# A change to a kernel

A Trainium2 kernel in raw Bass. Each change is traced through the code before it is run; then its result is given, and at the end why.

## The inputs

The reference program's inputs, by name, type and shape:

~~~text
x: float32 [2, 2048, 512]
ctx_2048: float32 [2, 128, 1024]
mask_S_fk1: float32 [2048]
mask_S_fk0: float32 [2048]
L0_xattn_Wq: float32 [512, 1024]
L0_xattn_Wk: float32 [1024, 1024]
L0_xattn_Wv: float32 [1024, 1024]
L0_xattn_Wo: float32 [1024, 512]
L0_xattn_bo: float32 [512]
L0_xattn_token_indices_A: int32 [2]
L0_xattn_token_indices_B: int32 [2]
L1_xattn_Wq: float32 [512, 1024]
L1_xattn_Wk: float32 [1024, 1024]
L1_xattn_Wv: float32 [1024, 1024]
L1_xattn_Wo: float32 [1024, 512]
L1_xattn_bo: float32 [512]
L1_xattn_token_indices_A: int32 [2]
L1_xattn_token_indices_B: int32 [2]
~~~

## The kernel

This version passes the check below.

~~~python
from contextlib import ExitStack
import concourse.bass as bass
from concourse import mybir
F32 = mybir.dt.float32
F32R = mybir.dt.float32r
I32 = mybir.dt.int32
ALU = mybir.AluOpType
ACT = mybir.ActivationFunctionType
AX_X = mybir.AxisListType.X
P = 128
LAYERS = 2
SUPPRESS = 20.0
def two_cross_attentions(nc, xT, ctxT, masks, Wk, Wv, Wq, Wo, bo, idx, yT):
    C, ROWS = xT.shape
    CT, BT = ctxT.shape
    HW = masks.shape[1]
    INNER = Wk.shape[2]
    B = ROWS // HW
    T = BT // B
    NI = idx.shape[1] // (2 * LAYERS)
    D = 64
    H = INNER // D
    PAIRS = H // 2
    Q = 512
    NCH = ROWS // Q
    CPB = HW // Q
    TOTAL = LAYERS * NCH
    XT = C // P
    KTL = CT // P
    NB = Q // P
    SCALE = float(D) ** -0.5
    SUP = 64
    MRW = 96
    AHEAD = 2
    NORM = 5
    assert T == P and PAIRS == 8 and XT == 4 and NB == 4 and NCH == 8 and B == 2
    km_d = nc.dram_tensor("km_d", (LAYERS * B, P, H * T), F32, kind="Internal").ap()
    kt_d = nc.dram_tensor("kt_d", (LAYERS * B, P, H * T), F32, kind="Internal").ap()
    v_d = nc.dram_tensor("v_d", (LAYERS * B, T, INNER), F32, kind="Internal").ap()
    sup_d = nc.dram_tensor("sup_d", (4, HW), F32, kind="Internal").ap()
    x1_d = nc.dram_tensor("x1_d", (C, ROWS), F32, kind="Internal").ap()
    with ExitStack() as ctx:
        def sb(name, shape, dt):
            return ctx.enter_context(nc.sbuf_tensor(name, shape, dt))
        def sem(name):
            return ctx.enter_context(nc.semaphore(name))
        wq_hi = sb("wq_hi", [P, PAIRS, XT, P], F32R)
        wq_lo = sb("wq_lo", [P, PAIRS, XT, P], F32R)
        wo_hi = sb("wo_hi", [P, 2, XT, 4, P], F32R)
        wo_lo = sb("wo_lo", [P, 2, XT, 4, P], F32R)
        km = sb("km", [P, H, T], F32R)
        kt = sb("kt", [P, H, T], F32R)
        v = sb("v", [P, INNER], F32)
        x_f = sb("x_f", [P, XT, Q], F32)
        x_hi = sb("x_hi", [P, XT, Q], F32R)
        x_lo = sb("x_lo", [P, XT, Q], F32R)
        qe = sb("qe", [P, 2, 2, Q], F32R)
        qt = sb("qt", [P, 2, 2, Q], F32R)
        probs = sb("probs", [P, 4, 2, Q], F32)
        o_f = sb("o_f", [P, 4, Q], F32)
        o_hi = sb("o_hi", [P, 8, Q], F32R)
        o_lo = sb("o_lo", [P, 8, Q], F32R)
        res = sb("res", [P, XT, Q], F32)
        w_st = sb("w_st", [P, 2, 4, P], F32)
        rec = sb("rec", [P, Q], F32)
        rec_hi = sb("rec_hi", [P, Q], F32R)
        rec_lo = sb("rec_lo", [P, Q], F32R)
        sup_c = sb("sup_c", [P, Q], F32R)
        mneg = sb("mneg", [P, 2, NB, 32], F32)
        ident = sb("ident", [P, P], F32)
        rsel = sb("rsel", [P, 4, P], F32R)
        ssel = sb("ssel", [P, 2, 32], F32)
        bo_s = sb("bo_s", [P, LAYERS, XT], F32)
        c_f = x_f[:, :, :].rearrange("p a (b n) -> p (a b) n", n=BT)
        c_hi = x_hi[:, :, :].rearrange("p a (b n) -> p (a b) n", n=BT)
        c_lo = x_lo[:, :, :].rearrange("p a (b n) -> p (a b) n", n=BT)
        stage = [res[:, 0:2, :], res[:, 2:4, :], o_f[:, 0:2, :], o_f[:, 2:4, :]]
        stage = [s.rearrange("p a b -> p (a b)") for s in stage]
        s_hi = [o_hi[:, 2 * i:2 * i + 2, :].rearrange("p a b -> p (a b)") for i in range(4)]
        s_lo = [o_lo[:, 2 * i:2 * i + 2, :].rearrange("p a b -> p (a b)") for i in range(4)]
        k_hi = qt[:, :, :, :].rearrange("p a b n -> p (a b n)")
        k_lo = qe[:, :, :, :].rearrange("p a b n -> p (a b n)")
        v_s = probs[:, 0:2, :, :].rearrange("p b n c -> p b (n c)")
        tok = rec
        ind = probs[:, 2, :, :].rearrange("p a n -> p (a n)")
        ind_a, ind_b, ind_n = (ind[:, i * T:(i + 1) * T] for i in range(3))
        idx_f = ind[:, 3 * T:3 * T + 2 * LAYERS * NI]
        idx_w = ind[:, 3 * T + 32:3 * T + 32 + 2 * LAYERS * NI]
        row_s = ind[:, 3 * T + 64:3 * T + 128]
        ints = probs[:, 3, 0, :].bitcast(I32)
        ext = sup_c[:, :].rearrange("p (l a t) -> p l a t", l=LAYERS, a=2)
        MR = 2 * HW // P
        m_f, m_hi, m_lo = w_st[0:MR, 0, 0, :], rec_hi[0:MR, 0:P], rec_lo[0:MR, 0:P]
        banks = [ctx.enter_context(nc.psum_tensor(f"bank{i}", [P, 512], F32)) for i in range(8)]
        q_ps, bc_ps, out_ps = banks[0], banks[2], banks[3]
        lg_ps = [banks[4], banks[5]]
        mx_ps = [banks[1], lg_ps[1]]
        pv_ps, sum_ps = banks[6], banks[7]
        c_in = sem("c_in")
        c_split = sem("c_split")
        w_in = [sem(f"w_in{i}") for i in range(4)]
        w_hi_done = sem("w_hi_done")
        w_lo_done = sem("w_lo_done")
        w_used = sem("w_used")
        k_hi_done = sem("k_hi_done")
        k_lo_done = sem("k_lo_done")
        k_out = sem("k_out")
        v_done = sem("v_done")
        v_out = sem("v_out")
        consts = sem("consts")
        pool_c = sem("pool_c")
        small_in = sem("small_in")
        sup_out = sem("sup_out")
        ext_out = sem("ext_out")
        x_in = sem("x_in")
        x_hi_done = sem("x_hi_done")
        x_lo_done = sem("x_lo_done")
        sup_in = sem("sup_in")
        km_in = [sem(f"km_in{i}") for i in range(2)]
        kt_in = [sem(f"kt_in{i}") for i in range(2)]
        v_in = [sem(f"v_in{i}") for i in range(2)]
        q_done = sem("q_done")
        qhi_done = sem("qhi_done")
        qlo_done = sem("qlo_done")
        qdup_done = sem("qdup_done")
        mz_done = sem("mz_done")
        mx_done = sem("mx_done")
        mred_done = sem("mred_done")
        mt_done = sem("mt_done")
        mrow_done = sem("mrow_done")
        lg_done = sem("lg_done")
        p_done = sem("p_done")
        pv_done = sem("pv_done")
        sum_done = sem("sum_done")
        oun_done = sem("oun_done")
        rec_raw = sem("rec_raw")
        rec_h = sem("rec_h")
        rec_done = sem("rec_done")
        bc_done = sem("bc_done")
        on_done = sem("on_done")
        oh_done = sem("oh_done")
        o_done = sem("o_done")
        out_done = sem("out_done")
        res_done = sem("res_done")
        r_in = [sem(f"r_in{i}") for i in range(XT)]
        y_out = [sem(f"y_out{i}") for i in range(XT)]
        sl_in = [sem("wq_sl_in"), sem("wo_sl_in")]
        sl_hi = [sem("wq_sl_hi"), sem("wo_sl_hi")]
        sl_lo = [sem("wq_sl_lo"), sem("wo_sl_lo")]
        block = ctx.enter_context(nc.Block())
        W_TILES = 2 * KTL
        KV = LAYERS * W_TILES
        K_STORES = 3 * 2 * B
        EXTRA = 8
        BIAS_STEPS = 4
        DVE_CONSTS = BIAS_STEPS + 5 + 8 + 24 + LAYERS * (2 * (1 + 2 * NI) + 2 + 4)
        POOL_CONSTS = 10
        def need(eng, s, count):
            if not isinstance(count, int) or count > 0:
                eng.wait_ge(s, count)
        def pair(g, s, off):
            i = s + off
            dg, i = i // PAIRS, i % PAIRS
            c = g + dg
            if isinstance(c, int) and not 0 <= c < TOTAL:
                return None
            return c * PAIRS + i, c, i
        def chunks(eng, step):
            for s in (6, 7):
                step(-1, s, 0)
            for layer in range(LAYERS):
                g0 = layer * NCH
                alone = range(2) if layer == 0 else range(g0, g0 + 1)
                for g in alone:
                    for s in range(PAIRS):
                        step(g, s, layer)
                with eng.Fori(alone[-1] + 1, g0 + NCH - 1) as g:
                    for s in range(PAIRS):
                        step(g, s, layer)
                for s in range(PAIRS):
                    step(g0 + NCH - 1, s, layer)
            for s in range(PAIRS):
                step(TOTAL, s, LAYERS - 1)
        def layer_of(g, layer):
            return g // NCH if isinstance(g, int) else layer
        @block.sync
        def _(sp):
            sp.dma_start(c_f, ctxT.rearrange("(k p) n -> p k n", p=P)).then_inc(c_in, 16)
            def w_load(w, l):
                need(sp, w_lo_done, l * W_TILES + w - 3)
                kk = w % KTL
                src = (Wk if w < KTL else Wv)[l, kk * P:(kk + 1) * P, :]
                sp.dma_start(stage[w % 4], src).then_inc(w_in[w % 4], 16)
            def layer_loads(l, first):
                for w in range(W_TILES):
                    w_load(w, l)
                    if w == 1 and first:
                        sp.dma_start(m_f, masks.rearrange("a (r n) -> (a r) n", n=P)).then_inc(small_in, 16)
                        sp.dma_start(ints[:, 0:2 * LAYERS * NI],
                                     idx.partition_broadcast(P)).then_inc(small_in, 16)
                        sp.dma_start(bo_s[:, :, :], bo.rearrange("p (l t) -> p l t", t=XT)).then_inc(small_in, 16)
                    if w == W_TILES - 4:
                        need(sp, k_hi_done, 4 * (l + 1))
                        need(sp, k_lo_done, 4 * (l + 1))
                        for part, dst, row in ((k_hi, km_d, 0), (k_lo, kt_d, 0), (k_hi, kt_d, D)):
                            src = part.bitcast(F32).rearrange("p (m b t) -> p m b t", m=PAIRS, b=B)
                            for b in range(B):
                                rows = dst[l * B + b, row:row + D, :].rearrange("d (m h t) -> d m h t", h=2, t=T)
                                for h in range(2):
                                    sp.dma_start(rows[:, :, h, :], src[h * D:(h + 1) * D, :, b, :]).then_inc(k_out, 16)
            layer_loads(0, True)
            layer_loads(1, False)
            for j in range(8):
                need(sp, w_lo_done, KV + j - 3)
                if j < 4:
                    src, dst = Wq[0, j * P:(j + 1) * P, :], stage[j % 4]
                else:
                    src = Wo[0, (j - 4) * 2 * P:(j - 3) * 2 * P, :].rearrange("(a p) n -> p a n", p=P)
                    dst = stage[j % 4].rearrange("p (a n) -> p a n", a=2)
                sp.dma_start(dst, src).then_inc(w_in[j % 4], 16)
            sp.wait_ge(consts, BIAS_STEPS)
            for i, part in enumerate((m_hi, m_lo)):
                for a in range(2):
                    sp.dma_start(sup_d[2 * a + i, :].rearrange("(r n) -> r n", n=P),
                                 part[a * MR // 2:(a + 1) * MR // 2, :].bitcast(F32)).then_inc(sup_out, 16)
            def index(value):
                return value if isinstance(value, int) else sp.snap(value)
            def load_x(c, layer):
                need(sp, x_lo_done, XT * c)
                src = xT if layer == 0 else x1_d
                if layer:
                    for t in range(XT):
                        sp.wait_ge(y_out[t], 16 * (c - NCH + 1))
                col = (c - layer * NCH) * Q
                sp.dma_start(x_f[:, :, :], src[:, bass.ds(col, Q)].rearrange("(t p) n -> p t n", p=P)).then_inc(x_in, 16)
            def load_sup(c):
                at = index(c % CPB)
                need(sp, mz_done, 2 * PAIRS * c)
                sp.dma_start(sup_c[SUP:SUP + 4, :].bitcast(F32), sup_d[:, bass.ds(at * Q, Q)]).then_inc(sup_in, 16)
            def load_k(c, half):
                lb = index(c // CPB)
                need(sp, lg_done, 2 * (PAIRS * (c - 1) + 4 * (half + 1)))
                hs = slice(half * 8 * T, (half + 1) * 8 * T)
                dst = km[:, half * 8:half * 8 + 8, :].rearrange("p h t -> p (h t)").bitcast(F32)
                if isinstance(c, int) and c == 0:
                    sp.dma_start(dst[SUP:P, :], km_d[lb, SUP:P, hs]).then_inc(km_in[half], 16)
                else:
                    sp.dma_start(dst[SUP:SUP + 4, :], km_d[lb, SUP:SUP + 4, hs]).then_inc(km_in[half], 16)
                sp.dma_start(dst[0:D, :], km_d[lb, 0:D, hs]).then_inc(km_in[half], 16)
                sp.dma_start(kt[:, half * 8:half * 8 + 8, :].rearrange("p h t -> p (h t)").bitcast(F32),
                             kt_d[lb, :, hs]).then_inc(kt_in[half], 16)
            def load_v(c, half):
                lb = index(c // CPB)
                need(sp, pv_done, PAIRS * (c - 1) + 4 * (half + 1))
                cs = slice(half * 512, (half + 1) * 512)
                sp.dma_start(v[:, cs], v_d[lb, :, cs]).then_inc(v_in[half], 16)
            def load_res(c, t, layer):
                need(sp, y_out[t], 16 * c)
                src = xT if layer == 0 else x1_d
                sp.dma_start(res[:, t, :], src[t * P:(t + 1) * P, bass.ds((c - layer * NCH + 1) * Q - Q, Q)]).then_inc(r_in[t], 16)
            sp.wait_ge(c_split, 4)
            load_x(0, 0)
            sp.wait_ge(k_out, 16 * K_STORES * LAYERS)
            sp.wait_ge(ext_out, 16 * LAYERS * B)
            load_k(0, 0)
            load_k(0, 1)
            sp.wait_ge(v_out, 16 * B * LAYERS)
            load_v(0, 0)
            load_v(0, 1)
            sp.wait_ge(sup_out, 16 * 4)
            sp.wait_ge(pool_c, POOL_CONSTS)
            load_sup(0)
            sp.wait_ge(w_lo_done, KV + EXTRA)
            def step(g, s, layer):
                inside = not isinstance(g, int)
                nxt = inside or g + 1 < TOTAL
                here = inside or 0 <= g < TOTAL
                before = inside or g >= 1
                if here and nxt:
                    if s == 0:
                        load_x(g + 1, layer_of(g + 1, layer))
                    if s == 5:
                        load_sup(g + 1)
                    if s == 4:
                        load_k(g + 1, 0)
                    if s == 5:
                        load_v(g + 1, 0)
                if here and before:
                    if s == 0:
                        load_k(g, 1)
                    if s == 1:
                        load_v(g, 1)
                if before and s == 0:
                    load_res(g - 1, XT - 1, layer_of(g - 1, layer))
                if here and s >= 5:
                    load_res(g, s - 5, layer_of(g, layer))
                if here and isinstance(g, int):
                    if g == NCH - 1:
                        need(sp, sl_lo[0], s)
                        sp.dma_start(w_st[:, 0, :, :], Wq[1, :, s * P:(s + 1) * P].rearrange("(k p) n -> p k n", p=P))\
                          .then_inc(sl_in[0], 16)
                    if g == NCH:
                        need(sp, sl_lo[1], s)
                        hf, t = s // 4, s % 4
                        src = Wo[1, hf * 4 * P:(hf + 1) * 4 * P, t * P:(t + 1) * P]
                        sp.dma_start(w_st[:, 1, :, :], src.rearrange("(k p) n -> p k n", p=P)).then_inc(sl_in[1], 16)
                if before and s >= 4:
                    t, c, lc = s - 4, g - 1, layer_of(g - 1, layer)
                    dst = yT if lc == LAYERS - 1 else x1_d
                    sp.wait_ge(res_done, PAIRS * c + s + 1)
                    sp.dma_start(dst[t * P:(t + 1) * P, bass.ds((c - lc * NCH + 1) * Q - Q, Q)], res[:, t, :]).then_inc(y_out[t], 16)
            chunks(sp, step)
            for t in range(XT):
                sp.wait_ge(y_out[t], 16 * TOTAL)
        @block.tensor
        def _(pe):
            pe.wait_ge(c_split, 4)
            for l in range(LAYERS):
                for w in range(W_TILES):
                    n, kk, sl = l * W_TILES + w, w % KTL, w % 4
                    pe.wait_ge(w_lo_done, n + 1)
                    parts = ((s_hi[sl], c_hi), (s_lo[sl], c_hi), (s_hi[sl], c_lo))
                    if w < KTL:
                        if w == 0 and l:
                            pe.wait_ge(k_lo_done, 4 * l)
                        for m in range(PAIRS):
                            for i, (wt, cx) in enumerate(parts):
                                mm = pe.matmul(banks[m // 2][:, (m % 2) * BT:(m % 2 + 1) * BT],
                                               wt[:, m * P:(m + 1) * P], cx[:, kk, :],
                                               start=(kk == 0 and i == 0 and m % 2 == 0),
                                               stop=(kk == KTL - 1 and i == 2), skip_group_check=True)
                    else:
                        if w == KTL and l:
                            pe.wait_ge(v_done, 4 * l)
                        for b in range(B):
                            for nh in range(2):
                                for i, (wt, cx) in enumerate(parts):
                                    mm = pe.matmul(banks[4 + 2 * b + nh][:, :], cx[:, kk, b * T:(b + 1) * T],
                                                   wt[:, nh * 512:(nh + 1) * 512],
                                                   start=(kk == 0 and i == 0), stop=(kk == KTL - 1 and i == 2))
                    mm.then_inc(w_used, 1)
            pe.wait_ge(k_lo_done, 4 * LAYERS)
            pe.wait_ge(v_done, 4 * LAYERS)
            pe.wait_ge(w_lo_done, KV + EXTRA)
            pe.wait_ge(consts, DVE_CONSTS)
            pe.wait_ge(pool_c, POOL_CONSTS)
            def logits(k, c, i):
                if i % 4 == 0:
                    pe.wait_ge(kt_in[i // 4], 16 * (c + 1))
                pe.wait_ge(qdup_done, k + 1)
                for h in range(2):
                    pe.wait_ge(qlo_done, 2 * k + h + 1)
                    pe.wait_ge(mrow_done, 2 * k + h + 1)
                    need(pe, p_done, 2 * k + h - 1)
                    hd = 2 * i + h
                    pe.matmul(lg_ps[h][:, :], km[:, hd, :], qe[:, i % 2, h, :], start=True, stop=False)
                    pe.matmul(lg_ps[h][:, :], kt[:, hd, :], qt[:, i % 2, h, :], start=False, stop=True)\
                      .then_inc(lg_done, 1)
            def spread(k, c, i):
                if i % 4 == 0:
                    pe.wait_ge(rec_done, 2 * c + i // 4 + 1)
                need(pe, on_done, k)
                pe.matmul(bc_ps[:, :], rsel[:, i % 4, :], rec_hi[:, :], start=True, stop=False)
                pe.matmul(bc_ps[:, :], rsel[:, i % 4, :], rec_lo[:, :], start=False, stop=True).then_inc(bc_done, 1)
            def maxima(k, c, i, h):
                if i % 4 == 0 and h == 0:
                    pe.wait_ge(km_in[i // 4], 32 * (c + 1))
                if h == 0:
                    pe.wait_ge(mz_done, 2 * k + 2)
                    need(pe, mrow_done, 2 * k)
                else:
                    need(pe, p_done, 2 * k)
                pe.wait_ge(qhi_done, 2 * k + h + 1)
                for n in range(NB):
                    mm = pe.matmul(mx_ps[h][:, n * T:(n + 1) * T], qe[:, i % 2, h, n * P:(n + 1) * P],
                                   km[:, 2 * i + h, :], start=True, stop=True)
                mm.then_inc(mx_done, 1)
            def turn_maxima(k, c, i):
                pe.wait_ge(mred_done, 2 * k + 2)
                for n in range(NB):
                    mm = pe.transpose(mx_ps[0][0:32, n * P:(n + 1) * P], mneg[:, i % 2, n, :], ident[:, :])
                mm.then_inc(mt_done, 1)
            def probs_v(k, c, i):
                if i % 4 == 0:
                    pe.wait_ge(v_in[i // 4], 16 * (c + 1))
                pe.wait_ge(p_done, 2 * k + 2)
                need(pe, oun_done, k)
                for h in range(2):
                    hd = 2 * i + h
                    mm = pe.matmul(pv_ps[h * D:(h + 1) * D, :], v[:, hd * D:(hd + 1) * D], probs[:, i % 4, h, :],
                                   start=True, stop=True)
                mm.then_inc(pv_done, 1)
            def denominators(k, c, i):
                rnd = (i // 2) % 2
                if rnd == 0:
                    need(pe, rec_raw, 2 * c + i // 4)
                for j in range(4):
                    mm = pe.matmul(sum_ps[32 * j:32 * j + 32, :], ssel[:, rnd, :], probs[:, (i - 1 + j // 2) % 4, j % 2, :],
                                   start=(rnd == 0), stop=(rnd == 1), skip_group_check=True)
                mm.then_inc(sum_done, 1)
            def project_q(k, c, i):
                if i == 0:
                    pe.wait_ge(x_hi_done, XT * (c + 1))
                if isinstance(c, int) and c == NCH:
                    pe.wait_ge(sl_lo[0], i + 1)
                need(pe, qhi_done, 2 * k)
                need(pe, qlo_done, 2 * k)
                n = 0
                for wt, xx in ((wq_hi, x_hi), (wq_lo, x_hi), (wq_hi, x_lo)):
                    if i == 0 and xx is x_lo:
                        pe.wait_ge(x_lo_done, XT * (c + 1))
                    for t in range(XT):
                        mm = pe.matmul(q_ps[:, :], wt[:, i, t, :], xx[:, t, :], start=(n == 0), stop=(n == 3 * XT - 1))
                        n += 1
                mm.then_inc(q_done, 1)
            def project_out(k, c, i, lc):
                hf, t = i // 4, i % 4
                if lc:
                    pe.wait_ge(sl_lo[1], i + 1)
                need(pe, res_done, k)
                for kk in range(4):
                    if t == 0:
                        pe.wait_ge(o_done, PAIRS * c + 4 * hf + kk + 1)
                    for n, (wt, oo) in enumerate(((wo_hi, o_hi), (wo_lo, o_hi), (wo_hi, o_lo))):
                        mm = pe.matmul(out_ps[:, :], wt[:, hf, t, kk, :], oo[:, 4 * hf + kk, :],
                                       start=(kk == 0 and n == 0), stop=(kk == 3 and n == 2))
                mm.then_inc(out_done, 1)
            def step(g, s, layer):
                now, ahead, far = pair(g, s, 0), pair(g, s, 1), pair(g, s, AHEAD)
                last, norm, unit = pair(g, s, -1), pair(g, s, -NORM), pair(g, s, -PAIRS)
                if now:
                    logits(*now)
                if last:
                    probs_v(*last)
                    if last[2] % 2:
                        denominators(*last)
                if ahead:
                    maxima(*ahead, 0)
                    maxima(*ahead, 1)
                if norm:
                    spread(*norm)
                if unit:
                    project_out(*unit, layer_of(unit[1], layer))
                if ahead:
                    turn_maxima(*ahead)
                if far:
                    project_q(*far)
            chunks(pe, step)
        @block.scalar
        def _(act):
            act.wait_ge(c_in, 16)
            nc.scalar.copy(c_hi[:, 0:4, :], c_f[:, 0:4, :]).then_inc(c_split, 1)
            nc.scalar.copy(c_hi[:, 4:8, :], c_f[:, 4:8, :]).then_inc(c_split, 1)
            for n in range(KV + EXTRA):
                l, w, sl = n // W_TILES, n % W_TILES, n % 4
                act.wait_ge(w_in[sl], 16 * (n // 4 + 1))
                if n < KV:
                    need(act, w_used, n - 3)
                    nc.scalar.copy(s_hi[sl], stage[sl]).then_inc(w_hi_done, 1)
                else:
                    j = n - KV
                    if j < 4:
                        dst = wq_hi[:, :, j, :]
                        src = stage[sl].rearrange("p (m c) -> p m c", c=P)
                    else:
                        dst = wo_hi[:, (j - 4) // 2, :, 2 * (j % 2):2 * (j % 2) + 2, :]
                        src = stage[sl].rearrange("p (a t c) -> p t a c", a=2, c=P)
                    nc.scalar.copy(dst, src).then_inc(w_hi_done, 1)
                if n < KV and w == KTL + 1:
                    act.wait_ge(w_used, l * W_TILES + KTL)
                    if l:
                        act.wait_ge(k_out, 16 * K_STORES * l)
                    for m in range(4):
                        nc.scalar.mul(k_hi[:, m * 512:(m + 1) * 512], banks[m][:, :], SCALE).then_inc(k_hi_done, 1)
                if n in (W_TILES + 1, KV + 1):
                    lv = n // W_TILES - 1
                    act.wait_ge(w_used, (lv + 1) * W_TILES)
                    if lv:
                        act.wait_ge(v_out, 16 * B * lv)
                    for m in range(4):
                        nc.scalar.copy(v_s[:, m // 2, (m % 2) * 512:(m % 2 + 1) * 512], banks[4 + m][:, :]).then_inc(v_done, 1)
                    act.wait_ge(v_done, 4 * (lv + 1))
                    for b in range(B):
                        act.dma_start(v_d[lv * B + b, :, :], v_s[:, b, :]).then_inc(v_out, 16)
            act.wait_ge(k_out, 16 * K_STORES * LAYERS)
            act.wait_ge(v_out, 16 * B * LAYERS)
            act.wait_ge(w_used, KV)
            act.wait_ge(w_lo_done, KV + EXTRA)
            def q_hi(k, c, i):
                act.wait_ge(q_done, k + 1)
                for h in range(2):
                    need(act, lg_done, 2 * k + h - 3)
                    nc.scalar.copy(qe[0:D, i % 2, h, :], q_ps[h * D:(h + 1) * D, :]).then_inc(qhi_done, 1)
            def exps(k, c, i):
                need(act, sum_done, PAIRS // 2 * c + i // 2 - 1)
                for h in range(2):
                    act.wait_ge(lg_done, 2 * k + h + 1)
                    nc.scalar.activation(probs[:, i % 4, h, :], lg_ps[h][:, :], ACT.Exp).then_inc(p_done, 1)
            def copy_o(k, c, i):
                act.wait_ge(pv_done, k + 1)
                need(act, o_done, k - 3)
                nc.scalar.copy(o_f[:, i % 4, :], pv_ps[:, :]).then_inc(oun_done, 1)
            def max_rows(k, c, i):
                act.wait_ge(mt_done, k + 1)
                for h in range(2):
                    nc.scalar.copy(qe[MRW:P, i % 2, h, :], mx_ps[0][0:32, :]).then_inc(mrow_done, 1)
            def split_x(c):
                act.wait_ge(x_in, 16 * (c + 1))
                need(act, q_done, PAIRS * c)
                for t in range(XT):
                    nc.scalar.copy(x_hi[:, t, :], x_f[:, t, :]).then_inc(x_hi_done, 1)
            def slice_hi(which, n, dst, s_used, used):
                act.wait_ge(sl_in[which], 16 * (n + 1))
                act.wait_ge(s_used, used)
                nc.scalar.copy(dst, w_st[:, which, :, :]).then_inc(sl_hi[which], 1)
            split_x(0)
            def step(g, s, layer):
                now, ahead, last = pair(g, s, 0), pair(g, s, 1), pair(g, s, -1)
                if ahead:
                    q_hi(*ahead)
                if now:
                    exps(*now)
                if s == 6 and (not isinstance(g, int) or 0 <= g < TOTAL - 1):
                    split_x(g + 1)
                if ahead:
                    max_rows(*ahead)
                if last:
                    copy_o(*last)
                if isinstance(g, int) and g == NCH - 1:
                    slice_hi(0, s, wq_hi[:, s, :, :], q_done, PAIRS * g + s + 1)
                if isinstance(g, int) and g == NCH:
                    for n in ([s - 1] if s else []) + ([s] if s == PAIRS - 1 else []):
                        slice_hi(1, n, wo_hi[:, n // 4, n % 4, :, :], out_done, PAIRS * (g - 1) + n + 1)
            chunks(act, step)
        @block.vector
        def _(dve):
            chain = [0]
            def link(ins):
                chain[0] += 1
                ins.then_inc(consts, 1)
                dve.wait_ge(consts, chain[0])
            dve.wait_ge(c_split, 2)
            for i in range(2):
                nc.vector.tensor_tensor(c_lo[:, 4 * i:4 * i + 4, :], c_f[:, 4 * i:4 * i + 4, :],
                                        c_hi[:, 4 * i:4 * i + 4, :], ALU.subtract).then_inc(c_split, 1)
            def bias_rows():
                dve.wait_ge(small_in, 16 * 3)
                rows = m_f
                link(nc.vector.tensor_scalar(rows, rows, -1.0, 1.0, ALU.mult, ALU.add))
                link(nc.vector.tensor_scalar(rows, rows, -SUPPRESS / 2, None, ALU.mult))
                link(nc.vector.tensor_copy(m_hi, rows))
                link(nc.vector.tensor_tensor(m_lo, rows, m_hi, ALU.subtract))
            def const_tables():
                dve.wait_ge(pool_c, 2)
                link(nc.vector.tensor_copy(idx_f, ints[:, 0:2 * LAYERS * NI]))
                link(nc.vector.tensor_copy(tok[:, 0:T], ints[:, 64:64 + T]))
                link(nc.vector.tensor_copy(row_s[:, 0:1], ints[:, 32:33]))
                link(nc.vector.tensor_scalar(idx_w, idx_f, float(T), None, ALU.add))
                link(nc.vector.tensor_scalar(ident[:, :], tok[:, 0:P], row_s[:, 0:1], None, ALU.is_equal))
                def is_row(dst, lo, hi):
                    link(nc.vector.tensor_scalar(dst, row_s[:, 0:1], float(lo), None, ALU.is_ge))
                    link(nc.vector.scalar_tensor_tensor(out=dst, in0=row_s[:, 0:1], scalar=float(hi), in1=dst,
                                                        op0=ALU.is_lt, op1=ALU.mult))
                for n, lo in enumerate((SUP, SUP + 2)):
                    is_row(row_s[:, 1 + n:2 + n], lo, lo + 2)
                for h in range(2):
                    is_row(row_s[:, 3 + h:4 + h], MRW + h, MRW + h + 1)
                for n in range(4):
                    for h in range(2):
                        r = 32 * (2 * (n % 2) + h) + n // 2
                        c0 = 5 + 2 * n + h
                        is_row(row_s[:, c0:c0 + 1], r, r + 1)
                        link(nc.vector.tensor_scalar(rsel[:, n, h * D:(h + 1) * D], tok[:, 0:D], 0.0,
                                                     row_s[:, c0:c0 + 1], ALU.mult, ALU.add))
                for l in range(LAYERS):
                    for a, dst in enumerate((ind_a, ind_b)):
                        link(nc.vector.memset(dst, 0.0))
                        for n in range(NI):
                            at = (2 * l + a) * NI + n
                            for col in (idx_f, idx_w):
                                link(nc.vector.scalar_tensor_tensor(out=dst, in0=tok[:, 0:T], scalar=col[:, at:at + 1],
                                                                    in1=dst, op0=ALU.is_equal, op1=ALU.max))
                    link(nc.vector.tensor_scalar(ind_n, ind_b, -1.0, 1.0, ALU.mult, ALU.add))
                    link(nc.vector.tensor_tensor(ind_a, ind_a, ind_n, ALU.mult))
                    for h in range(2):
                        link(nc.vector.tensor_scalar(ind_n, ind_a, row_s[:, 1:2], row_s[:, 3 + h:4 + h], ALU.mult, ALU.add))
                        link(nc.vector.scalar_tensor_tensor(out=ext[:, l, h, :], in0=ind_b, scalar=row_s[:, 2:3], in1=ind_n,
                                                            op0=ALU.mult, op1=ALU.add))
            for n in range(KV + EXTRA):
                l, w, sl = n // W_TILES, n % W_TILES, n % 4
                dve.wait_ge(w_hi_done, n + 1)
                if n < KV:
                    nc.vector.tensor_tensor(s_lo[sl], stage[sl], s_hi[sl], ALU.subtract).then_inc(w_lo_done, 1)
                else:
                    j = n - KV
                    if j < 4:
                        dst, hi = wq_lo[:, :, j, :], wq_hi[:, :, j, :]
                        src = stage[sl].rearrange("p (m c) -> p m c", c=P)
                        nc.vector.tensor_tensor(dst, src, hi, ALU.subtract).then_inc(w_lo_done, 1)
                    else:
                        a0 = 2 * (j % 2)
                        dst = wo_lo[:, (j - 4) // 2, :, a0:a0 + 2, :]
                        hi = wo_hi[:, (j - 4) // 2, :, a0:a0 + 2, :]
                        src = stage[sl].rearrange("p (a t c) -> p t a c", a=2, c=P)
                        nc.vector.tensor_tensor(dst, src, hi, ALU.subtract).then_inc(w_lo_done, 1)
                if n == 3:
                    bias_rows()
                if n == 5:
                    const_tables()
                if n < KV and w == KTL + 1:
                    for m in range(4):
                        dve.wait_ge(k_hi_done, 4 * l + m + 1)
                        nc.vector.scalar_tensor_tensor(out=k_lo[:, m * 512:(m + 1) * 512], in0=banks[m][:, :], scalar=SCALE,
                                                       in1=k_hi[:, m * 512:(m + 1) * 512], op0=ALU.mult,
                                                       op1=ALU.subtract).then_inc(k_lo_done, 1)
            assert chain[0] == DVE_CONSTS, chain[0]
            dve.wait_ge(k_out, 16 * K_STORES * LAYERS)
            def q_lo(k, c, i):
                for h in range(2):
                    dve.wait_ge(qhi_done, 2 * k + h + 1)
                    need(dve, lg_done, 2 * k + h - 3)
                    nc.vector.tensor_tensor(qt[D:P, i % 2, h, :], q_ps[h * D:(h + 1) * D, :], qe[0:D, i % 2, h, :],
                                            ALU.subtract).then_inc(qlo_done, 1)
            def q_dup(k, c, i):
                nc.vector.tensor_copy(qt[0:D, i % 2, :, :], qe[0:D, i % 2, :, :]).then_inc(qdup_done, 1)
            def row_max(k, c, i, h):
                dve.wait_ge(mx_done, 2 * k + h + 1)
                if h == 0:
                    need(dve, mt_done, k - 1)
                nc.vector.tensor_reduce(mneg[:, i % 2, :, h], mx_ps[h][:, :].rearrange("p (n t) -> p n t", t=T), AX_X,
                                        ALU.max, negate=True).then_inc(mred_done, 1)
            def normalise(k, c, i):
                dve.wait_ge(bc_done, k + 1)
                dve.wait_ge(oun_done, k + 1)
                nc.vector.tensor_tensor(o_f[:, i % 4, :], o_f[:, i % 4, :], bc_ps[:, :], ALU.mult).then_inc(on_done, 1)
            def split_o(k, c, i):
                need(dve, out_done, PAIRS * c + 4 * (i // 4) - 4)
                dve.wait_ge(on_done, k + 1)
                nc.vector.tensor_copy(o_hi[:, i, :], o_f[:, i % 4, :]).then_inc(oh_done, 1)
                dve.wait_ge(oh_done, k + 1)
                nc.vector.tensor_tensor(o_lo[:, i, :], o_f[:, i % 4, :], o_hi[:, i, :], ALU.subtract).then_inc(o_done, 1)
            def reciprocals(k, c, i):
                n = 2 * c + i // 4
                dve.wait_ge(sum_done, 2 * n + 2)
                nc.vector.reciprocal(rec[:, :], sum_ps[:, :]).then_inc(rec_raw, 1)
                need(dve, bc_done, 4 * n)
                dve.wait_ge(rec_raw, n + 1)
                nc.vector.tensor_copy(rec_hi[:, :], rec[:, :]).then_inc(rec_h, 1)
                dve.wait_ge(rec_h, n + 1)
                nc.vector.tensor_tensor(rec_lo[:, :], rec[:, :], rec_hi[:, :], ALU.subtract).then_inc(rec_done, 1)
            def add_out(k, c, i, lc):
                hf, t = i // 4, i % 4
                dve.wait_ge(out_done, k + 1)
                if hf == 0:
                    dve.wait_ge(r_in[t], 16 * (c + 1))
                    ins = nc.vector.scalar_tensor_tensor(out=res[:, t, :], in0=out_ps[:, :], scalar=bo_s[:, lc, t:t + 1],
                                                         in1=res[:, t, :], op0=ALU.add, op1=ALU.add)
                else:
                    dve.wait_ge(res_done, k - 3)
                    ins = nc.vector.tensor_tensor(res[:, t, :], out_ps[:, :], res[:, t, :], ALU.add)
                ins.then_inc(res_done, 1)
            def split_x(c):
                for t in range(XT):
                    dve.wait_ge(x_hi_done, XT * c + t + 1)
                    nc.vector.tensor_tensor(x_lo[:, t, :], x_f[:, t, :], x_hi[:, t, :], ALU.subtract).then_inc(x_lo_done, 1)
            def slice_lo(which, n, dst, hi):
                dve.wait_ge(sl_hi[which], n + 1)
                nc.vector.tensor_tensor(dst, w_st[:, which, :, :], hi, ALU.subtract).then_inc(sl_lo[which], 1)
            split_x(0)
            def step(g, s, layer):
                ahead, last, norm, unit = pair(g, s, 1), pair(g, s, -1), pair(g, s, -NORM), pair(g, s, -PAIRS)
                if ahead:
                    q_lo(*ahead)
                    q_dup(*ahead)
                    row_max(*ahead, 0)
                    row_max(*ahead, 1)
                if s == 6 and (not isinstance(g, int) or 0 <= g < TOTAL - 1):
                    split_x(g + 1)
                if norm:
                    normalise(*norm)
                    split_o(*norm)
                if unit:
                    add_out(*unit, layer_of(unit[1], layer))
                if last and last[2] % 4 == 3:
                    reciprocals(*last)
                if isinstance(g, int) and g == NCH - 1:
                    slice_lo(0, s, wq_lo[:, s, :, :], wq_hi[:, s, :, :])
                if isinstance(g, int) and g == NCH:
                    for n in ([s - 1] if s else []) + ([s] if s == PAIRS - 1 else []):
                        slice_lo(1, n, wo_lo[:, n // 4, n % 4, :, :], wo_hi[:, n // 4, n % 4, :, :])
            chunks(dve, step)
        @block.gpsimd
        def _(pool):
            nc.gpsimd.iota(ints[:, 64:64 + T], pattern=[[1, T]], base=0, channel_multiplier=0).then_inc(pool_c, 1)
            nc.gpsimd.iota(ints[:, 32:33], pattern=[[0, 1]], base=0, channel_multiplier=1).then_inc(pool_c, 1)
            nc.gpsimd.memset(mneg[:, :, :, :], 0.0).then_inc(pool_c, 1)
            for r in range(2):
                nc.gpsimd.memset(ssel[:, r, 0:1], 1.0 - r).then_inc(pool_c, 1)
                nc.gpsimd.memset(ssel[:, r, 1:2], float(r)).then_inc(pool_c, 1)
                nc.gpsimd.memset(ssel[:, r, 2:32], 1.0 - r).then_inc(pool_c, 1)
            pool.wait_ge(consts, DVE_CONSTS)
            for l in range(LAYERS):
                for b in range(B):
                    rows = km_d[l * B + b, SUP:P, :].rearrange("p (m n) -> p m n", m=PAIRS)
                    src = ext[SUP:P, l, :, :].bitcast(F32).rearrange("p a t -> p (a t)").unsqueeze(1).to_broadcast([P - SUP, PAIRS, 2 * T])
                    pool.dma_start(rows, src).then_inc(ext_out, 16)
            pool.wait_ge(ext_out, 16 * LAYERS * B)
            pool.wait_ge(pool_c, POOL_CONSTS - 1)
            nc.gpsimd.memset(sup_c[SUP:P, :].bitcast(F32), 0.0).then_inc(pool_c, 1)
            pool.wait_ge(pool_c, POOL_CONSTS)
            pool.wait_ge(k_out, 16 * K_STORES * LAYERS)
            def rows(k, c, i):
                need(pool, lg_done, 2 * k - 2)
                if i == 0:
                    pool.wait_ge(sup_in, 16 * (c + 1))
                for h in range(2):
                    src = sup_c[SUP:P, :].bitcast(F32)
                    nc.gpsimd.tensor_tensor(qe[SUP:P, i % 2, h, :], src, src, ALU.add).then_inc(mz_done, 1)
            def step(g, s, layer):
                far = pair(g, s, AHEAD)
                if far:
                    rows(*far)
            chunks(pool, step)
def kernel(**inputs):
    import numpy as np
    import concourse.bacc as bacc
    from concourse.bass_utils import run_bass_kernel_spmd
    a = {k: np.asarray(x) for k, x in inputs.items()}
    Bn, HWn, Cn = a["x"].shape
    lay = ("L0_xattn_", "L1_xattn_")
    arrays = {
        "xT": np.ascontiguousarray(a["x"].reshape(Bn * HWn, Cn).T),
        "ctxT": np.ascontiguousarray(a["ctx_2048"].reshape(-1, a["ctx_2048"].shape[-1]).T),
        "masks": np.stack([a["mask_S_fk1"], a["mask_S_fk0"]]),
        "Wk": np.stack([a[l + "Wk"] for l in lay]),
        "Wv": np.stack([a[l + "Wv"] for l in lay]),
        "Wq": np.stack([a[l + "Wq"] for l in lay]),
        "Wo": np.stack([a[l + "Wo"] for l in lay]),
        "bo": np.ascontiguousarray(np.stack([a[l + "bo"] for l in lay]).reshape(-1, P).T),
        "idx": np.concatenate([a[l + "token_indices_" + s] for l in lay for s in "AB"])[None, :],
    }
    nc = bacc.Bacc("TRN2", target_bir_lowering=False, num_devices=1)
    args = [nc.dram_tensor(n, x.shape, mybir.dt.from_np(x.dtype), kind="ExternalInput").ap() for n, x in arrays.items()]
    yT = nc.dram_tensor("yT", (Cn, Bn * HWn), F32, kind="ExternalOutput").ap()
    two_cross_attentions(nc, *args, yT)
    r = run_bass_kernel_spmd(nc, [arrays], core_ids=[0])
    return np.ascontiguousarray(r.results[0]["yT"].T).reshape(Bn, HWn, Cn)
~~~

## The check

Each version is built for the chip and then run in the instruction-level simulator with its race detector on. The run must end, and the outputs must be finite and agree with the reference within bounds. A version can fail by a data race, a semaphore race, a deadlock, NaN or inf, wrong values, a read of memory that it has not written, or a refusal by the build. The simulator fills memory that was never written with NaN and refuses most reads of bytes that still belong to an earlier tile.

## Change 1, to the kernel above

~~~diff
--- before.py
+++ after.py
@@ -144,7 +144,7 @@
         res_done = sem("res_done")
         r_in = [sem(f"r_in{i}") for i in range(XT)]
         y_out = [sem(f"y_out{i}") for i in range(XT)]
-        sl_in = [sem("wq_sl_in"), sem("wo_sl_in")]
+        sl_in = [[sem(f"{w}_sl_in{i}") for i in range(2)] for w in ("wq", "wo")]
         sl_hi = [sem("wq_sl_hi"), sem("wo_sl_hi")]
         sl_lo = [sem("wq_sl_lo"), sem("wo_sl_lo")]
         block = ctx.enter_context(nc.Block())
@@ -296,14 +296,16 @@
                     load_res(g, s - 5, layer_of(g, layer))
                 if here and isinstance(g, int):
                     if g == NCH - 1:
-                        need(sp, sl_lo[0], s)
-                        sp.dma_start(w_st[:, 0, :, :], Wq[1, :, s * P:(s + 1) * P].rearrange("(k p) n -> p k n", p=P))\
-                          .then_inc(sl_in[0], 16)
+                        need(sp, sl_lo[0], s - 1)
+                        sp.dma_start(w_st[:, s % 2, :, :], Wq[1, :, s * P:(s + 1) * P].rearrange("(k p) n -> p k n", p=P))\
+                          .then_inc(sl_in[0][s % 2], 16)
                     if g == NCH:
-                        need(sp, sl_lo[1], s)
+                        if s == 0:
+                            sp.wait_ge(sl_lo[0], PAIRS)
+                        need(sp, sl_lo[1], s - 1)
                         hf, t = s // 4, s % 4
                         src = Wo[1, hf * 4 * P:(hf + 1) * 4 * P, t * P:(t + 1) * P]
-                        sp.dma_start(w_st[:, 1, :, :], src.rearrange("(k p) n -> p k n", p=P)).then_inc(sl_in[1], 16)
+                        sp.dma_start(w_st[:, s % 2, :, :], src.rearrange("(k p) n -> p k n", p=P)).then_inc(sl_in[1][s % 2], 16)
                 if before and s >= 4:
                     t, c, lc = s - 4, g - 1, layer_of(g - 1, layer)
                     dst = yT if lc == LAYERS - 1 else x1_d
@@ -413,18 +415,20 @@
                         mm = pe.matmul(q_ps[:, :], wt[:, i, t, :], xx[:, t, :], start=(n == 0), stop=(n == 3 * XT - 1))
                         n += 1
                 mm.then_inc(q_done, 1)
-            def project_out(k, c, i, lc):
+            def project_out(k, c, i, tiles, lc):
                 hf, t = i // 4, i % 4
-                if lc:
-                    pe.wait_ge(sl_lo[1], i + 1)
-                need(pe, res_done, k)
-                for kk in range(4):
+                if tiles[0] == 0:
+                    if lc:
+                        pe.wait_ge(sl_lo[1], i + 1)
+                    need(pe, res_done, k)
+                for kk in tiles:
                     if t == 0:
                         pe.wait_ge(o_done, PAIRS * c + 4 * hf + kk + 1)
                     for n, (wt, oo) in enumerate(((wo_hi, o_hi), (wo_lo, o_hi), (wo_hi, o_lo))):
                         mm = pe.matmul(out_ps[:, :], wt[:, hf, t, kk, :], oo[:, 4 * hf + kk, :],
                                        start=(kk == 0 and n == 0), stop=(kk == 3 and n == 2))
-                mm.then_inc(out_done, 1)
+                if tiles[-1] == 3:
+                    mm.then_inc(out_done, 1)
             def step(g, s, layer):
                 now, ahead, far = pair(g, s, 0), pair(g, s, 1), pair(g, s, AHEAD)
                 last, norm, unit = pair(g, s, -1), pair(g, s, -NORM), pair(g, s, -PAIRS)
@@ -436,13 +440,16 @@
                         denominators(*last)
                 if ahead:
                     maxima(*ahead, 0)
-                    maxima(*ahead, 1)
                 if norm:
                     spread(*norm)
+                if ahead:
+                    maxima(*ahead, 1)
                 if unit:
-                    project_out(*unit, layer_of(unit[1], layer))
+                    project_out(*unit, range(3), layer_of(unit[1], layer))
                 if ahead:
                     turn_maxima(*ahead)
+                if unit:
+                    project_out(*unit, range(3, 4), layer_of(unit[1], layer))
                 if far:
                     project_q(*far)
             chunks(pe, step)
@@ -496,6 +503,9 @@
                 for h in range(2):
                     act.wait_ge(lg_done, 2 * k + h + 1)
                     nc.scalar.activation(probs[:, i % 4, h, :], lg_ps[h][:, :], ACT.Exp).then_inc(p_done, 1)
+            def q_dup(k, c, i):
+                act.wait_ge(qhi_done, 2 * k + 2)
+                nc.scalar.copy(qt[0:D, i % 2, :, :], qe[0:D, i % 2, :, :]).then_inc(qdup_done, 1)
             def copy_o(k, c, i):
                 act.wait_ge(pv_done, k + 1)
                 need(act, o_done, k - 3)
@@ -509,10 +519,10 @@
                 need(act, q_done, PAIRS * c)
                 for t in range(XT):
                     nc.scalar.copy(x_hi[:, t, :], x_f[:, t, :]).then_inc(x_hi_done, 1)
-            def slice_hi(which, n, dst, s_used, used):
-                act.wait_ge(sl_in[which], 16 * (n + 1))
+            def slice_hi(which, n, slot, dst, s_used, used):
+                act.wait_ge(sl_in[which][slot], 16 * (n // 2 + 1))
                 act.wait_ge(s_used, used)
-                nc.scalar.copy(dst, w_st[:, which, :, :]).then_inc(sl_hi[which], 1)
+                nc.scalar.copy(dst, w_st[:, slot, :, :]).then_inc(sl_hi[which], 1)
             split_x(0)
             def step(g, s, layer):
                 now, ahead, last = pair(g, s, 0), pair(g, s, 1), pair(g, s, -1)
@@ -520,6 +530,8 @@
                     q_hi(*ahead)
                 if now:
                     exps(*now)
+                if ahead:
+                    q_dup(*ahead)
                 if s == 6 and (not isinstance(g, int) or 0 <= g < TOTAL - 1):
                     split_x(g + 1)
                 if ahead:
@@ -527,10 +539,10 @@
                 if last:
                     copy_o(*last)
                 if isinstance(g, int) and g == NCH - 1:
-                    slice_hi(0, s, wq_hi[:, s, :, :], q_done, PAIRS * g + s + 1)
+                    slice_hi(0, s, s % 2, wq_hi[:, s, :, :], q_done, PAIRS * g + s + 1)
                 if isinstance(g, int) and g == NCH:
                     for n in ([s - 1] if s else []) + ([s] if s == PAIRS - 1 else []):
-                        slice_hi(1, n, wo_hi[:, n // 4, n % 4, :, :], out_done, PAIRS * (g - 1) + n + 1)
+                        slice_hi(1, n, n % 2, wo_hi[:, n // 4, n % 4, :, :], out_done, PAIRS * (g - 1) + n + 1)
             chunks(act, step)
         @block.vector
         def _(dve):
@@ -621,8 +633,6 @@
                     need(dve, lg_done, 2 * k + h - 3)
                     nc.vector.tensor_tensor(qt[D:P, i % 2, h, :], q_ps[h * D:(h + 1) * D, :], qe[0:D, i % 2, h, :],
                                             ALU.subtract).then_inc(qlo_done, 1)
-            def q_dup(k, c, i):
-                nc.vector.tensor_copy(qt[0:D, i % 2, :, :], qe[0:D, i % 2, :, :]).then_inc(qdup_done, 1)
             def row_max(k, c, i, h):
                 dve.wait_ge(mx_done, 2 * k + h + 1)
                 if h == 0:
@@ -663,15 +673,14 @@
                 for t in range(XT):
                     dve.wait_ge(x_hi_done, XT * c + t + 1)
                     nc.vector.tensor_tensor(x_lo[:, t, :], x_f[:, t, :], x_hi[:, t, :], ALU.subtract).then_inc(x_lo_done, 1)
-            def slice_lo(which, n, dst, hi):
+            def slice_lo(which, n, slot, dst, hi):
                 dve.wait_ge(sl_hi[which], n + 1)
-                nc.vector.tensor_tensor(dst, w_st[:, which, :, :], hi, ALU.subtract).then_inc(sl_lo[which], 1)
+                nc.vector.tensor_tensor(dst, w_st[:, slot, :, :], hi, ALU.subtract).then_inc(sl_lo[which], 1)
             split_x(0)
             def step(g, s, layer):
                 ahead, last, norm, unit = pair(g, s, 1), pair(g, s, -1), pair(g, s, -NORM), pair(g, s, -PAIRS)
                 if ahead:
                     q_lo(*ahead)
-                    q_dup(*ahead)
                     row_max(*ahead, 0)
                     row_max(*ahead, 1)
                 if s == 6 and (not isinstance(g, int) or 0 <= g < TOTAL - 1):
@@ -679,15 +688,15 @@
                 if norm:
                     normalise(*norm)
                     split_o(*norm)
+                if last and last[2] % 4 == 3:
+                    reciprocals(*last)
                 if unit:
                     add_out(*unit, layer_of(unit[1], layer))
-                if last and last[2] % 4 == 3:
-                    reciprocals(*last)
                 if isinstance(g, int) and g == NCH - 1:
-                    slice_lo(0, s, wq_lo[:, s, :, :], wq_hi[:, s, :, :])
+                    slice_lo(0, s, s % 2, wq_lo[:, s, :, :], wq_hi[:, s, :, :])
                 if isinstance(g, int) and g == NCH:
                     for n in ([s - 1] if s else []) + ([s] if s == PAIRS - 1 else []):
-                        slice_lo(1, n, wo_lo[:, n // 4, n % 4, :, :], wo_hi[:, n // 4, n % 4, :, :])
+                        slice_lo(1, n, n % 2, wo_lo[:, n // 4, n % 4, :, :], wo_hi[:, n // 4, n % 4, :, :])
             chunks(dve, step)
         @block.gpsimd
         def _(pool):
~~~

### Trace

1. The diff in order.
 - `sl_in` becomes two pairs of semaphores, one per slot of `w_st`.
 - SP: Wq and Wo slices alternate over `w_st[:, s % 2]`; the reuse waits drop from `s` to `s - 1`; `sl_lo[0] >= PAIRS` is added at g = 8, s = 0.
 - PE: `project_out` takes `tiles`; step runs `maxima(…,1)` after `spread`, and `project_out` as kk 0..2, then `turn_maxima`, then kk 3 (banks 1, 2, 3, 5).
 - ACT: gains `q_dup` (writes `qt[0:D]`, increments `qdup_done`); `slice_hi` takes a slot.
 - DVE: loses `q_dup`; `slice_lo` takes a slot; `reciprocals` moves ahead of `add_out`.

2. Semaphores. `sl_in[which][slot]` is a list of two lists, and every use has two indices. The declarations total about 68, and the chip has 256.

3. Wq slices, g = 7.
 - s = 0 and s = 1 load slots 0 and 1 with no reuse wait. Slot 0 last held `m_f`. SP waited `consts` ≥ 4 before the `sup_d` stores, whose source is `rec_hi`/`rec_lo`, so the reads of `m_f` are past. Slot 1 had no earlier user.
 - s = 2 waits `sl_lo[0]` ≥ 1, so slice 0 is subtracted. That subtract follows `sl_hi[0]` ≥ 1, so the ACT read is done too.
 - s = 7 waits ≥ 6, meaning slices 0..5 are done; slot 1 last held slice 5.
 - ACT waits `16 * (n // 2 + 1)`: n = 0 and n = 1 want 16 on their own semaphores, n = 7 wants 64 on slot 1, the fourth load there.
 - Can two DMAs be in flight on one semaphore? Load s starts only after slice s-2 was consumed, hence after its full 16 arrived. The Trainium skill's DMA page warns of two in-flight DMAs sharing a semaphore; that does not occur.

4. Wo slices, g = 8. s = 0 and s = 1 overwrite slots holding Wq slices 6 and 7; `sp.wait_ge(sl_lo[0], PAIRS)` covers both. s = 2 waits `sl_lo[1]` ≥ 1. ACT and DVE handle n = s-1 at step s, and n = 6 and 7 at s = 7, with slot `n % 2`, matching the loader.

5. Does the new SP wait close a cycle? It needs `slice_lo(0, 7)`, last in DVE step (7,7).
 - That step wants `mx_done` for pair 64. PE needs `km_in[0]` from `load_k(8, 0)` at SP (7,4), and `mz_done` from Pool, whose `sup_in` was issued at SP (7,5).
 - `q_done` 65 needs `x_hi_done` 36, from `load_x(8)` at SP (7,0), and `sl_lo[0]` ≥ 1.
 - `add_out` of pair 55 has hf = 1 and wants no new residual load. SP at (7,7) already waits `res_done` ≥ 56.
 - ACT's `slice_hi(0, 7)` wants `q_done` ≥ 64, from PE step (7,5).
 - Every SP transfer these use comes before the wait, so no cycle forms. What SP issues after it is only Wo slice 0 and later work.

6. `slice_hi(1, n)` and the split projection. `out_done` ≥ 57 + n now comes from the kk = 3 tail. MATMULs complete in program order, so the first three tiles have also finished reading `wo_hi`. For n = 7 PE issues the tail at (8,7), and ACT waits at the end of its step after `max_rows` and `copy_o`; PE needs nothing later from ACT to get there.

7. `project_out`, k = 0: `range(3)` has tiles[0] = 0, starts bank 3 at kk = 0, n = 0, and does not increment. `range(3, 4)` has no start; stop lands on n = 2 and the increment follows. Between them `turn_maxima` writes bank 1. The PSUM page says a first_mm clears bits only in its own bank, so bank 3's partial sum survives. DVE reads bank 3 only after `out_done`, and the next group's start waits `res_done`.
 At t = 0 tile 3 still waits `o_done` 8c + 4hf + 4; no wait is lost.

8. Can the split or the moved `maxima` stall? At step (c+1, 0), DVE runs `row_max` for the ahead pair, then `normalise`/`split_o` of (c,3). PE issues maxima 0, spread of (c,3), maxima 1, tiles 0..2 (needing `o_done` for (c,2), one step old), `turn_maxima`, then tile 3. Spread asks `on_done` k and, at i = 0 or 4, `rec_done` from DVE's preceding step. None of maxima 0, spread and maxima 1 asks DVE for something behind the blocked `row_max(…, 1)`.
 Moved maxima 1 writes bank 5 after `p_done` 2k, so exp of the previous pair has read it; spread writes bank 2.

9. `reciprocals` ahead of `add_out`: it wants `sum_done` 2n + 2, from denominators early in the same PE step, and `bc_done` 4n. At (c,4) the latter covers pair (c-1,7), spread in that step; at (c+1,0) it covers (c,3), likewise. Neither needs `res_done` of that step. Its chain `rec_raw`, `rec_h` is unchanged.

10. `q_dup` on ACT. Waits lost with the DVE copy: `qhi_done` 2k + 2 and `lg_done` 2k - 2 from `q_lo`.
 - The first is explicit in the new function, which covers ACT's own write-then-read of `qe`.
 - The second: `q_hi(k)` for h = 1 waited `lg_done` 2k - 2 earlier on ACT, so both logits of pair k-2, readers of this `qt` slot, are done. In addition `exps` of k-1 waited `lg_done` 2k.
 - For k = 0 the slot held `k_hi`; ACT waits `k_out` 16·12·2 before the loop, and those stores were issued after `k_lo_done`, so DVE's reads are past as well.
 - DVE's `q_lo` writes `qt[D:P]`, disjoint from `qt[0:D]`; both only read `qe[0:D]`. Pool and `max_rows` write partitions 64 and up.
 - Operands: 64 partitions at start 0, free shape 2×512, SBUF to SBUF, FP32R both ways. ACT may write SBUF, and it already writes F32R elsewhere. A copy of already rounded values leaves them alone.

11. Does `q_dup` after `exps` deadlock? Pair 0: step (-1,7) has no now, so ACT does `q_hi(0)`, `q_dup(0)`; logits(0) comes in PE step (0,0). Middle: exps(k-1) waits logits(k-1), whose `qdup_done` k came from ACT's preceding step. Pair 127 is copied at (15,6), and step (15,7) has no ahead pair. The total is 128 increments.

12. Weighing. No fault was found. The riskiest new access is ACT's write of `qt[0:D]` while PE may still read that slot; it is closed by `need(act, lg_done, 2 * k + h - 3)` in `q_hi`. Next is the Wo load over Wq's slots, closed by `sp.wait_ge(sl_lo[0], PAIRS)`. The forecast is a pass; what remains is an F32R source on the ACT copy, about which the Trainium skill does not say anything against.

Verdict before the run: it passes the check (chance of passing: 90 in 100).

### Result

The version passed the check.

## Why change 1 passed

A near version failed with a semaphore race:

~~~text
SemaphoreRace: Activation (I-6122) waits for semaphore $160 wq_sl_in >= 16, which can be met by SP (I-379) (incremented it to 16) and also by SP (I-382) (incremented it to 32): on hardware the wait may pass after either.
~~~

From that version to this one:

~~~diff
--- before.py
+++ after.py
@@ -145,5 +145,5 @@
         r_in = [sem(f"r_in{i}") for i in range(XT)]
         y_out = [sem(f"y_out{i}") for i in range(XT)]
-        sl_in = [sem("wq_sl_in"), sem("wo_sl_in")]
+        sl_in = [[sem(f"{w}_sl_in{i}") for i in range(2)] for w in ("wq", "wo")]
         sl_hi = [sem("wq_sl_hi"), sem("wo_sl_hi")]
         sl_lo = [sem("wq_sl_lo"), sem("wo_sl_lo")]
@@ -299,5 +299,5 @@
                         need(sp, sl_lo[0], s - 1)
                         sp.dma_start(w_st[:, s % 2, :, :], Wq[1, :, s * P:(s + 1) * P].rearrange("(k p) n -> p k n", p=P))\
-                          .then_inc(sl_in[0], 16)
+                          .then_inc(sl_in[0][s % 2], 16)
                     if g == NCH:
                         if s == 0:
@@ -306,5 +306,5 @@
                         hf, t = s // 4, s % 4
                         src = Wo[1, hf * 4 * P:(hf + 1) * 4 * P, t * P:(t + 1) * P]
-                        sp.dma_start(w_st[:, s % 2, :, :], src.rearrange("(k p) n -> p k n", p=P)).then_inc(sl_in[1], 16)
+                        sp.dma_start(w_st[:, s % 2, :, :], src.rearrange("(k p) n -> p k n", p=P)).then_inc(sl_in[1][s % 2], 16)
                 if before and s >= 4:
                     t, c, lc = s - 4, g - 1, layer_of(g - 1, layer)
@@ -521,5 +521,5 @@
                     nc.scalar.copy(x_hi[:, t, :], x_f[:, t, :]).then_inc(x_hi_done, 1)
             def slice_hi(which, n, slot, dst, s_used, used):
-                act.wait_ge(sl_in[which], 16 * (n + 1))
+                act.wait_ge(sl_in[which][slot], 16 * (n // 2 + 1))
                 act.wait_ge(s_used, used)
                 nc.scalar.copy(dst, w_st[:, slot, :, :]).then_inc(sl_hi[which], 1)
~~~

It holds because each `w_st` slot has its own load semaphore. With the reuse wait lowered to `need(sp, sl_lo[0], s - 1)`, the loads at s = 0 and s = 1 both issue without a reuse wait and can be in flight together.

In the near version both incremented `sl_in[0]`, and the consumer waited `16 * (n + 1)`. The message says the first such wait, `wq_sl_in` >= 16, can be met by SP I-379 or SP I-382. They are likely the loads of slices 0 and 1. ACT could then copy slot 0 while slice 0 is only partly there.

In the passing version `.then_inc(sl_in[0][s % 2], 16)` separates the two. `act.wait_ge(sl_in[which][slot], 16 * (n // 2 + 1))` wants 16, 32, 48, 64 per slot. A second load into a slot issues only after `sl_lo` shows that slot's slice subtracted, hence after its 16 arrived. The Wo loads follow the same pattern.

The rule comes from the message. The Trainium skill's DMA page states it too: when two DMAs in flight share a semaphore, a wait that counts only one of them can pass early, since parts of both fill the count. The earlier kernel shared one semaphore safely, because `need(sp, sl_lo[0], s)` kept one load in flight.

On a chip. No chip run of this version is shown, and a pass in the simulator leaves that open.

The trace in hindsight. The forecast was right. Step 3 decided it: it asked whether two DMAs can be in flight on one semaphore and closed that with the consumption of slice s-2 before load s. Recounted: s = 7 waits 6, n = 7 wants 64, `q_done` reaches 64 in step (7,5), `qdup_done` totals 128, and 68 semaphores are declared.

The pass settles, for the simulator, the F32R source of the ACT copy left open in step 12, and the cycle question of step 5. Step 12 ranked the `qt` write riskiest; the near version shows the load semaphores were the nearer danger.

To carry over. When a DMA stage goes from one slot to two and its reuse wait is relaxed by one, check that loads now in flight together increment different semaphores where a wait counts only some of them, and that the consumer's count is then per slot.
